# A change to a kernel

A Trainium2 kernel in Tile. Each change is traced through the code before it is run; then its result is given, and at the end why.

## The inputs

From the reference program:

~~~python
kernel_name = 'mk_prb_d1_jaxref_r4_ea2a1b'
~~~

The reference program's inputs, by name, type and shape:

~~~text
L0_attn_u: float32 [1, 2048, 1024]
L0_attn_Lambda_ri: float32 [64, 2]
L0_attn_p_ri: float32 [64, 2]
L0_attn_q_ri: float32 [64, 2]
L0_attn_Vc_ri: float32 [64, 64, 2]
L0_attn_Ct_ri: float32 [1, 64, 2]
L0_attn_Bp: float32 [64, 1]
L0_attn_D: float32 [1]
L0_attn_log_step: float32 [1]
L0_ffn_gate_Wq: int32 [2752, 512]
L0_ffn_up_Wq: int32 [2752, 512]
L0_ffn_down_Wq: int32 [1024, 1376]
L0_ffn_gate_scale: float32 [2752, 16]
L0_ffn_gate_zero: float32 [2752, 16]
L0_ffn_up_scale: float32 [2752, 16]
L0_ffn_up_zero: float32 [2752, 16]
L0_ffn_down_scale: float32 [1024, 43]
L0_ffn_down_zero: float32 [1024, 43]
~~~

## The kernel

This version passes the check below.

~~~python
import numpy as np
import concourse.bass as bass
from concourse import mybir
F16 = mybir.dt.float16
F32 = mybir.dt.float32
I32 = mybir.dt.int32
AF = mybir.ActivationFunctionType
ALU = mybir.AluOpType
PSUM = bass.MemoryType.PSUM
DRAM = bass.MemoryType.DRAM
P = 128
T = 2048
H = 1024
INTER = 2752
NPAIR = 10
NJ = 21
N_GRAN = 2 * NJ + 1 + 2 * NPAIR + 2
G_MIX = 2 * NJ
G_WD = G_MIX + 1
S4_AT = 8
BEHIND = {4: 12, 5: 15}
WD_AT = (4, 5, 6, 7, 12, 13, 14, 15, 16, 17)
XS_AT = range(10, 16)
XS_ORDER = (0, 1, 3, 4, 5, 7)
G_WP = G_WD + 2 * NPAIR
XS = 64.0
WS = 1024.0
HS = 4.0
KS = 64.0
EPS = 1e-5
OFF = np.array([64 * b + 2 * (31 - r) + n for b in range(2) for n in range(2) for r in range(32)])
PROD = {1: (0, 3), 2: (1, 1), 3: (6, 0), 4: (3, 6), 5: (2, 2), 6: (5, 5), 7: (4, 4)}
GROUPS = [(0, 4), (4, 7), (7, 10)]
class Engine:
    def __init__(self, tc, engine):
        self.tc, self.engine, self.pin = tc, engine, False
    def __getattr__(self, name):
        method = getattr(self.engine, name)
        def issue(*args, **kw):
            ins = method(*args, **kw)
            return self.tc.keep_in_program_order(ins) if self.pin else ins
        return issue
def build(nc, tc, x, xp, raw_d, sz_d, par_d, vct_d, tab_d, csrow_d, out):
    from contextlib import ExitStack
    es = ExitStack()
    with es:
        pool = lambda name, **k: es.enter_context(tc.tile_pool(name=name, **k))
        dr = pool("dr", bufs=1, space=DRAM)
        cst = pool("cst", bufs=1)
        u8 = pool("u8", bufs=14)
        hp_ = pool("h", bufs=10)
        hfp = pool("hf", bufs=3)
        psp = pool("ps", bufs=8, space=PSUM)
        XSP = [[dr.tile([P, 2, 4, 512], F16, name=f"XSP{c}{f}") for f in range(4)] for c in range(2)]
        HSP = [dr.tile([7, P, NPAIR, 1024], F16, name=f"HSP{c}") for c in range(2)]
        HPL = [dr.tile([P, 2, 3, 512], F16, name=f"HPL{c}") for c in range(2)]
        WDN = dr.tile([7, P, NPAIR, 1024], F16, name="WDN")
        WPN = dr.tile([P, 2, 2048], F16, name="WPN")
        KP = dr.tile([2, 1280], F16, name="KP")
        def htile(name):
            return hp_.tile([P, 512], F32, tag="h", name=name)
        def bank(name):
            return psp.tile([P, 512], F32, tag="ps", name=name)
        V, A = Engine(tc, nc.vector), Engine(tc, nc.scalar)
        SP, G, PE = Engine(tc, nc.sync), nc.gpsimd, nc.tensor
        warm = cst.tile([P, 1], F32, name="warm")
        G.memset(warm, 0.0)
        A.activation(warm, warm, AF.Silu)
        mhalf = cst.tile([P, 1], F32, name="mhalf")
        G.memset(mhalf, -0.5)
        xf = {}
        def xtile(cp, f):
            if (cp, f) not in xf:
                xf[cp, f] = u8.tile([P, 2, 4, 512], F16, tag="u8", name=f"x{cp}_{f}")
            return xf[cp, f]
        def split(dst, src):
            A.copy(dst[:, 0], src)
            V.tensor_tensor(dst[:, 1], src, dst[:, 0], ALU.subtract)
        def to_xt(cp, f, s, src):
            SP.dma_start_transpose(
                xtile(cp, f).rearrange("p a b c -> p (a b) c")[:, :, s * P : (s + 1) * P],
                src.rearrange("p a b -> p (a b)"),
            )
        def piece(name):
            return hfp.tile([P, 2, 2, 512], F16, tag="hf", name=name)
        xin = {}
        def fetch(*ts):
            for t in ts:
                xin[t] = u8.tile([P, 2048], F32, tag="u8", name=f"n{t}")
                SP.dma_start(xin[t][:, 0:1024], xp[t * P : (t + 1) * P, :])
        rs, los = {}, {}
        def norm_stat(t):
            st = cst.tile([P, 2, 6], F32, tag="st", bufs=3, name=f"st{t}")
            for i in range(2):
                V.bn_stats(st[:, i, :], xin[t][:, 512 * i : 512 * i + 512])
            mv = cst.tile([P, 2], F32, tag="mv", bufs=3, name=f"mv{t}")
            V.bn_aggr(mv, st)
            r = rs[t] = cst.tile([P, 2], F32, tag="rs", bufs=3, name=f"rs{t}")
            G.tensor_scalar(r[:, 0:1], mv[:, 1:2], EPS, XS**-2, ALU.add, ALU.mult)
            G.tensor_tensor(r[:, 0:1], r[:, 0:1], mhalf, ALU.pow)
            G.tensor_scalar(r[:, 1:2], mv[:, 0:1], r[:, 0:1], -1.0, ALU.mult, ALU.mult)
        def halves(t):
            pc = xin[t][:, 1024:2048].bitcast(F16).rearrange("p (a b c) -> p a b c", a=2, b=2)
            return xin[t][:, 0:1024].rearrange("p (a b) -> p a b", a=2), pc
        def norm_hi(t):
            xv, pc = halves(t)
            A.activation(xv, xv, AF.Identity, bias=rs[t][:, 1:2], scale=rs[t][:, 0:1])
            A.copy(pc[:, :, 0], xv)
        def norm_lo(t):
            xv, pc = halves(t)
            los[t] = V.tensor_tensor(pc[:, :, 1], xv, pc[:, :, 0], ALU.subtract)
            cp, c, s = t // 8, t // 4 % 2, t % 4
            for i in range(2):
                to_xt(cp, (3, 1, 7, 0)[2 * c + i], s, pc[:, i])
        def norm(t):
            norm_stat(t)
            norm_hi(t)
            norm_lo(t)
        def combine(cp, half):
            ks = slice(2 * half, 2 * half + 2)
            hl = lambda f: [xtile(cp, f)[:, i, ks, :] for i in range(2)]
            a, c = (piece(f"{n}{cp}{half}").rearrange("p a b c -> p (a b c)").bitcast(F32)
                    .rearrange("p (a b) -> p a b", a=2) for n in ("ta", "tc"))
            def put(f, src):
                d = hl(f)
                A.copy(d[0], src)
                V.tensor_tensor(d[1], src, d[0], ALU.subtract)
            (h11, l11), (h12, l12), (h21, l21), (h22, l22) = (hl(f) for f in (3, 7, 1, 0))
            V.tensor_tensor(a, h12, h11, ALU.subtract)
            V.tensor_tensor(a, a, l12, ALU.add)
            V.tensor_tensor(a, a, l11, ALU.subtract)
            put(2, a)
            V.tensor_tensor(a, h22, a, ALU.subtract)
            V.tensor_tensor(a, a, l22, ALU.add)
            put(5, a)
            V.tensor_tensor(c, h21, a, ALU.subtract)
            V.tensor_tensor(c, c, l21, ALU.add)
            put(6, c)
            V.tensor_tensor(a, a, h11, ALU.subtract)
            V.tensor_tensor(a, a, l11, ALU.subtract)
            put(4, a)
        ea = ExitStack()
        with ea:
            poola = lambda name, **k: ea.enter_context(tc.tile_pool(name=name, **k))
            wfp = poola("wf", bufs=4)
            natp = poola("nat", bufs=2)
            dqp = poola("dq", bufs=2)
            rawt = {}
            def load_raw(gi):
                raw = dqp.tile([P, 16, 32], I32, tag="raw", name=f"raw{gi}")
                ld = SP if gi < 4 or gi == G_MIX else G
                ld.dma_start(raw, raw_d[gi].rearrange("p (a b) -> p a b", a=16))
                sz = dqp.tile([P, 2, 16], F32, tag="sz", bufs=4, name=f"sz{gi}")
                ld.dma_start(sz, sz_d[gi])
                return raw, sz
            def unpack(gi):
                raw, sz = load_raw(gi) if gi not in rawt else rawt.pop(gi)
                w = dqp.tile([P, 7, 256], F32, tag="w", bufs=2, name=f"w{gi}")
                wv = w.rearrange("p a b -> p (a b)")[:, 0:1024]
                q = wv.bitcast(I32).rearrange("p (a b c) -> p a b c", a=16, b=2)
                V.tensor_scalar(q[:, :, 0, :], raw, 4, 15, ALU.logical_shift_right, ALU.bitwise_and)
                V.tensor_scalar(q[:, :, 1, :], raw, 15, None, ALU.bitwise_and)
                return w, sz
            def scale_v(w, sz):
                w3 = w.rearrange("p a b -> p (a b)")[:, 0:1024].rearrange("p (a b) -> p a b", a=16)
                bc = lambda k: sz[:, k].unsqueeze(2).to_broadcast([P, 16, 64])
                V.tensor_tensor(w3, w3.bitcast(I32), bc(1), ALU.subtract)
                V.scalar_tensor_tensor(w3, w3, WS, bc(0), ALU.mult, ALU.mult)
            def scale_a(gi, w, sz):
                wv = w.rearrange("p a b -> p (a b)")
                sc = dqp.tile([P, 2, 16], F32, tag="sc", name=f"sc{gi}")
                G.tensor_scalar(sc[:, 0], sz[:, 0], WS, None, ALU.mult)
                G.tensor_tensor(sz[:, 1], sz[:, 1], sc[:, 0], ALU.mult)
                G.tensor_scalar(sc[:, 1], sz[:, 1], -1.0, None, ALU.mult)
                for g in range(16):
                    A.activation(
                        wv[:, 64 * g : 64 * g + 64], wv[:, 64 * g : 64 * g + 64].bitcast(I32), AF.Identity,
                        bias=sc[:, 1, g : g + 1], scale=sc[:, 0, g : g + 1],
                    )
            def dequant(gi, on_act=True):
                w, sz = unpack(gi)
                if on_act:
                    scale_a(gi, w, sz)
                else:
                    scale_v(w, sz)
                return w
            def factors(gi, w, b_side):
                op = ALU.subtract if b_side else ALU.add
                V.tensor_tensor(w[:, 4], w[:, 0], w[:, 2], ALU.subtract)
                V.tensor_tensor(w[:, 2], w[:, 2], w[:, 3], op)
                if b_side:
                    V.tensor_tensor(w[:, 5], w[:, 0], w[:, 2], ALU.subtract)
                else:
                    V.tensor_tensor(w[:, 5], w[:, 2], w[:, 0], ALU.subtract)
                V.tensor_tensor(w[:, 6], w[:, 1], w[:, 5], ALU.subtract)
                nat = natp.tile([P, 7, 2, 256], F16, tag="nat", name=f"nat{gi}")
                split(nat.rearrange("p f a b -> p a f b"), w)
                return nat
            def plain_hi(gi, w):
                nat = natp.tile([P, 2, 1024], F16, tag="nat", name=f"natp{gi}")
                A.copy(nat[:, 0], w.rearrange("p a b -> p (a b)")[:, :1024])
                return nat
            def plain_lo(nat, w):
                V.tensor_tensor(nat[:, 1], w.rearrange("p a b -> p (a b)")[:, :1024], nat[:, 0], ALU.subtract)
            def plain_t(gi, nat):
                pl, tag = (hfp, "hf") if gi == G_MIX else (wfp, "wf")
                wf = pl.tile([P, 16, P], F16, tag=tag, name=f"wf{gi}")
                last[0] = SP.dma_start_transpose(wf, nat.rearrange("p a b -> p (a b)"))
                return wf
            last = [None]
            def keep_x(cp, f):
                with tc.issue_after(last[0].ins):
                    SP.dma_start(XSP[cp][f], xf[cp, (3, 1, 7, 0)[f]])
            def load_w(j):
                r = []
                for gi in (2 * j, 2 * j + 1):
                    if gi in BEHIND:
                        with tc.issue_after(los[BEHIND[gi]].ins):
                            w, sz = unpack(gi)
                        scale_a(gi, w, sz)
                    else:
                        w = dequant(gi)
                    nat = factors(gi, w, False)
                    wf = wfp.tile([P, 28, P], F16, tag="wf", name=f"wf{gi}")
                    last[0] = SP.dma_start_transpose(wf, nat.rearrange("p a b c -> p (a b c)"))
                    r.append(wf)
                return r
            def load_wd(p):
                for kq in range(2):
                    gi = G_WD + 2 * p + kq
                    nat = factors(gi, dequant(gi), True)
                    SP.dma_start(
                        WDN[:, :, p, 512 * kq : 512 * kq + 512].rearrange("f p c -> p f c"),
                        nat.rearrange("p f a b -> p f (a b)"),
                    )
            def load_wp(i):
                gi = G_WP + i
                w = dequant(gi)
                nat = plain_hi(gi, w)
                plain_lo(nat, w)
                SP.dma_start(WPN[:, i, :], nat.rearrange("p a b -> p (a b)"))
            PASS = ((0, 0), (0, 1), (1, 0))
            def plain(ps, w, cp, c, by_tile=False):
                xt = [xtile(cp, f) for f in ((3, 1), (7, 0))[c]]
                for ts in [slice(s * P, s * P + P) for s in range(4)] if by_tile else [slice(0, 512)]:
                    for k in range(8):
                        for n, (wi, xi) in enumerate(PASS):
                            PE.matmul(ps[:, ts], w(k, wi), xt[k // 4][:, xi, k % 4, ts],
                                      start=(k == 0 and n == 0), stop=(k == 7 and n == 2))
            def mix(wm, cp, c, by_tile=False):
                ps = bank(f"mix{cp}{c}")
                plain(ps, lambda k, wi: wm[:, 8 * wi + k, :], cp, c, by_tile)
                return ps
            def mix_h(cp, c, ps):
                hi = slice(64, 128)
                sa = htile(f"msa{cp}{c}")
                A.activation(sa[hi], ps[0:64], AF.Silu, scale=1.0 / (XS * WS))
                V.scalar_tensor_tensor(sa[hi], ps[hi], HS / (XS * WS), sa[hi], ALU.mult, ALU.mult)
                pc = piece(f"mpc{cp}{c}")
                A.copy(pc[hi, 0, 0], sa[hi])
                V.tensor_tensor(pc[hi, 0, 1], sa[hi], pc[hi, 0, 0], ALU.subtract)
                SP.dma_start(HPL[cp][0:64, c, 2, :], pc[hi, 0, 0])
                SP.dma_start(HPL[cp][64:128, c, 2, :], pc[hi, 0, 1])
            slots = {}
            def gate_up(j, cp, wf):
                def prod(i, ps, start, stop):
                    fa, fb = PROD[i]
                    xt = xtile(cp, fb)
                    for kt in range(4):
                        for n, (wi, xi) in enumerate(PASS):
                            PE.matmul(
                                ps, wf[kt // 2][:, 4 * fa + 2 * wi + kt % 2, :], xt[:, xi, kt, :],
                                start=(start and kt == 0 and n == 0), stop=(stop and kt == 3 and n == 2),
                                skip_group_check=not start,
                            )
                nm = f"{j}_{cp}"
                isc = 1.0 / (XS * WS)
                bA, bB = bank("A" + nm), bank("B" + nm)
                prod(1, bA, True, True)
                u2 = htile("u2_" + nm)
                A.copy(u2, bA)
                prod(6, bB, True, True)
                V.tensor_tensor(u2, bB, u2, ALU.add)
                prod(2, bA, False, True)
                sa = htile("sa_" + nm)
                A.activation(sa, bA, AF.Silu, scale=isc)
                bC = bank("C" + nm)
                prod(7, bC, True, True)
                u3 = htile("u3_" + nm)
                V.tensor_tensor(u3, bC, u2, ALU.add)
                bD = bank("D" + nm)
                prod(5, bD, True, True)
                hb = htile("hb_" + nm)
                V.tensor_tensor(hb, bD, u3, ALU.add)
                prod(4, bC, False, True)
                ha = htile("ha_" + nm)
                V.tensor_tensor(ha, bC, u2, ALU.add)
                V.scalar_tensor_tensor(ha, ha, HS * isc, sa, ALU.mult, ALU.mult)
                prod(3, bD, False, True)
                V.tensor_tensor(u2, bD, u2, ALU.add)
                A.activation(u2, u2, AF.Silu, scale=isc)
                V.scalar_tensor_tensor(hb, hb, HS * isc, u2, ALU.mult, ALU.mult)
                finish_h(j, cp, ha, hb)
            def gate_up_plain(j, cp, c, wf):
                nm = f"{j}_{cp}{c}"
                isc = 1.0 / (XS * WS)
                bg, bu = bank("g" + nm), bank("u" + nm)
                for m, ps in ((0, bg), (1, bu)):
                    plain(ps, lambda k, wi: wf[k % 4 // 2][:, 8 * wi + 4 * m + k // 4 * 2 + k % 2, :], cp, c)
                h = htile("h_" + nm)
                A.activation(h, bg, AF.Silu, scale=isc)
                V.scalar_tensor_tensor(h, bu, HS * isc, h, ALU.mult, ALU.mult)
                return h
            def finish_h(j, cp, ha, hb):
                nm = f"{j}_{cp}"
                if j == NJ - 1:
                    pc = piece("hpl" + nm)
                    split(pc[:, 0], ha)
                    split(pc[:, 1], hb)
                    SP.dma_start(HPL[cp][:, :, 0:2, :], pc)
                    return
                if j % 2 == 0:
                    slots[cp] = (ha, hb)
                    return
                s0, s2 = slots.pop(cp)
                s1, s3 = ha, hb
                pr = j // 2
                def emit(f0, srcs):
                    pc = piece(f"hf{nm}_{f0}")
                    for i, s in enumerate(srcs):
                        split(pc[:, i], s)
                    n = len(srcs)
                    SP.dma_start(
                        HSP[cp][f0 : f0 + n, :, pr, :].rearrange("f p c -> p f c"),
                        pc[:, :n].rearrange("p f a b -> p f (a b)"),
                    )
                emit(0, (s0, s1))
                s4 = htile("s4_" + nm)
                V.tensor_tensor(s4, s0, s2, ALU.subtract)
                V.tensor_tensor(s2, s2, s3, ALU.add)
                V.tensor_tensor(s0, s2, s0, ALU.subtract)
                V.tensor_tensor(s1, s1, s0, ALU.subtract)
                emit(5, (s0, s1))
                emit(2, (s2, s3))
                emit(4, (s4,))
            s4p = cst.tile([P, 208], F32, name="s4p")
            sm, wx, cf, tmp = s4p[:, 0:32], s4p[:, 32:36], s4p[:, 36:44], s4p[:, 44:46]
            sv = s4p[:, 48:112].rearrange("p (a b) -> p a b", a=8)
            w12 = s4p[:, 112:208].rearrange("p (a b) -> p a b", a=12)
            sgn, ebase = sm[:, 26:27], sm[:, 27:28]
            def s4_coefficients():
                vct = dqp.tile([P, 512], F32, tag="raw", name="s4v")
                SP.dma_start(sm[:, 0:28], par_d)
                SP.dma_start(vct[0:64, 0:257], vct_d)
                G.tensor_scalar(sm[:, 30:31], sm[:, 25:26], -1.0, None, ALU.mult)
                G.tensor_tensor(sm[:, 31:32], ebase, sm[:, 30:31], ALU.pow)
                G.tensor_scalar(sm[:, 28:29], sm[:, 31:32], 2.0, None, ALU.mult)
                G.tensor_scalar(sm[:, 29:31], sm[:, 16:18], -1.0, None, ALU.mult)
                pb = bank("s4b")
                PE.matmul(pb[:, 0:1], vct[0:64, 0:128], vct[0:64, 256:257], start=True, stop=True)
                PE.matmul(pb[:, 1:2], vct[0:64, 128:256], vct[0:64, 256:257], start=True, stop=True)
                V.tensor_tensor(wx[:, 0:1], pb[:, 0:1], sgn, ALU.mult)
                V.tensor_tensor(wx[:, 1:2], sm[:, 22:23], sgn, ALU.mult)
                V.tensor_copy(wx[:, 2:3], pb[:, 1:2])
                V.tensor_copy(wx[:, 3:4], sm[:, 23:24])
                for a in range(2):
                    ur, ui = sm[:, 18 + 2 * a : 19 + 2 * a], sm[:, 19 + 2 * a : 20 + 2 * a]
                    V.tensor_scalar(tmp, wx[:, 2:4], ui, None, ALU.mult)
                    V.scalar_tensor_tensor(cf[:, 2 * a : 2 * a + 2], wx[:, 0:2], ur, tmp, ALU.mult, ALU.add)
                    V.tensor_scalar(tmp, wx[:, 0:2], ui, None, ALU.mult)
                    V.scalar_tensor_tensor(cf[:, 4 + 2 * a : 6 + 2 * a], wx[:, 2:4], ur, tmp, ALU.mult, ALU.subtract)
            def s4_cauchy(qt):
                work = natp.tile([P, 4, 256], F32, tag="nat", name=f"s4n{qt}")
                cs, sn, di, d2 = (work[:, i] for i in range(4))
                SP.dma_start(cs, csrow_d[0, 256 * qt : 256 * qt + 256].partition_broadcast(P))
                SP.dma_start(sn, csrow_d[1, 256 * qt : 256 * qt + 256].partition_broadcast(P))
                V.tensor_scalar(sn, sn, sm[:, 28:29], None, ALU.mult)
                V.scalar_tensor_tensor(di, cs, sm[:, 30:31], sn, ALU.mult, ALU.add)
                V.tensor_scalar(cs, cs, sm[:, 29:30], None, ALU.mult)
                V.tensor_tensor(d2, di, di, ALU.mult)
                V.tensor_tensor(sn, cs, cs, ALU.mult)
                V.tensor_tensor(d2, d2, sn, ALU.add)
                V.reciprocal(d2, d2)
                V.tensor_tensor(sn[0:64], cs[0:64], d2[0:64], ALU.mult)
                V.scalar_tensor_tensor(sn[64:128], di[64:128], -1.0, d2[64:128], ALU.mult, ALU.mult)
                rr = sn.rearrange("p (a b) -> p b a", b=8)
                ps = bank(f"s4s{qt}")
                rows = slice(32 * qt, 32 * qt + 32)
                for l1 in range(8):
                    PE.matmul(ps[rows, 8 * l1 : 8 * l1 + 8], rr[:, l1, :], cf, start=True, stop=True)
                V.tensor_copy(s4p[rows, 48:112], ps[rows, 0:64])
            def s4_kernel():
                big = dqp.tile([P, 1280], F32, tag="w", name="s4a")
                tab, tab2, z = big[:, 0:512], big[:, 512:784], big[:, 784:1168]
                SP.dma_start(tab, tab_d[0])
                SP.dma_start(tab2[0:8], tab_d[1, 0:8, 0:272])
                co, si = sm[:, 0:8], sm[:, 8:16]
                S = lambda i: sv[:, :, i]
                W = lambda i: w12[:, i, :]
                tt = V.tensor_tensor
                M, AD, SB = ALU.mult, ALU.add, ALU.subtract
                tt(W(0), S(1), S(2), M)
                tt(W(2), S(5), S(6), M)
                tt(W(0), W(0), W(2), SB)
                tt(W(1), S(1), S(6), M)
                tt(W(2), S(5), S(2), M)
                tt(W(1), W(1), W(2), AD)
                tt(W(0), W(0), co, M)
                tt(W(1), W(1), co, M)
                tt(W(3), S(3), co, M)
                V.tensor_scalar(W(3), W(3), 1.0, None, AD)
                tt(W(4), S(7), co, M)
                tt(W(5), W(3), W(3), M)
                tt(W(2), W(4), W(4), M)
                tt(W(5), W(5), W(2), AD)
                V.reciprocal(W(5), W(5))
                tt(W(6), W(0), W(3), M)
                tt(W(2), W(1), W(4), M)
                tt(W(6), W(6), W(2), AD)
                tt(W(6), W(6), W(5), M)
                tt(W(6), S(0), W(6), SB)
                tt(W(7), W(1), W(3), M)
                tt(W(2), W(0), W(4), M)
                tt(W(7), W(7), W(2), SB)
                tt(W(7), W(7), W(5), M)
                tt(W(7), S(4), W(7), SB)
                tt(W(8), W(6), co, M)
                tt(W(2), W(7), si, M)
                tt(W(8), W(8), W(2), SB)
                tt(W(9), W(7), co, M)
                tt(W(2), W(6), si, M)
                tt(W(9), W(9), W(2), AD)
                py = bank("s4y")
                pk = py[0:8, 256:384]
                PE.matmul(py[0:8, 0:256], W(8), tab[:, 0:256], start=True, stop=False)
                PE.matmul(py[0:8, 0:256], W(9), tab[:, 256:512], start=False, stop=True)
                tc_, ts_ = tab2[0:8, 0:128], tab2[0:8, 128:256]
                yr, yi = py[0:8, 0:128], py[0:8, 128:256]
                zt = z[0:8, 256:384]
                tt(z[0:8, 0:128], yr, tc_, M)
                tt(zt, yi, ts_, M)
                tt(z[0:8, 0:128], z[0:8, 0:128], zt, SB)
                tt(z[0:8, 128:256], yr, ts_, M)
                tt(zt, yi, tc_, M)
                tt(z[0:8, 128:256], z[0:8, 128:256], zt, AD)
                PE.matmul(pk, tab2[0:8, 256:264], z[0:8, 0:128], start=True, stop=False)
                PE.matmul(pk, tab2[0:8, 264:272], z[0:8, 128:256], start=False, stop=True)
                k = z[:, 256:384]
                V.tensor_copy(k[0:8], pk)
                V.scalar_tensor_tensor(k[0:1, 0:1], sm[0:1, 24:25], KS, k[0:1, 0:1], M, AD)
                kh = cst.tile([8, 2, P], F16, tag="s4kh", name="s4kh")
                split(kh, k[0:8])
                zr = cst.tile([2, P], F16, tag="s4zr", name="s4zr")
                G.memset(zr, 0.0)
                SP.dma_start(KP[:, 0:128], zr)
                SP.dma_start(KP[:, 128:1152].rearrange("a (b c) -> b a c", b=8), kh)
            V.pin = A.pin = SP.pin = True
            fetch(0)
            rawt[G_MIX] = load_raw(G_MIX)
            fetch(1, 2)
            rawt[0] = load_raw(0)
            fetch(3)
            norm_stat(0)
            wq, sq = unpack(G_MIX)
            rawt[1] = load_raw(1)
            fetch(4)
            norm_hi(0)
            scale_v(wq, sq)
            norm_stat(1)
            natm = plain_hi(G_MIX, wq)
            norm_lo(0)
            plain_lo(natm, wq)
            wm = plain_t(G_MIX, natm)
            norm_hi(1)
            w0, s0 = unpack(0)
            norm_stat(2)
            norm_lo(1)
            fetch(5)
            rawt[2] = load_raw(2)
            norm_hi(2)
            w1, s1 = unpack(1)
            norm_stat(3)
            scale_v(w0, s0)
            norm_lo(2)
            rawt[3] = load_raw(3)
            fetch(6)
            norm_hi(3)
            scale_v(w1, s1)
            nat0 = plain_hi(0, w0)
            norm_lo(3)
            plain_lo(nat0, w0)
            wt = {0: [plain_t(0, nat0)]}
            fetch(7)
            nat1 = plain_hi(1, w1)
            norm_stat(4)
            plain_lo(nat1, w1)
            wt[0].append(plain_t(1, nat1))
            fetch(8)
            pm = mix(wm, 0, 0, by_tile=True)
            norm_hi(4)
            norm_stat(5)
            norm_hi(5)
            norm_lo(4)
            norm_stat(6)
            norm_hi(6)
            norm_lo(5)
            fetch(9)
            norm_stat(7)
            norm_hi(7)
            norm_lo(6)
            w2, s2 = unpack(2)
            scale_a(2, w2, s2)
            norm_lo(7)
            fetch(10, 11)
            w3, s3 = unpack(3)
            nat2 = plain_hi(2, w2)
            scale_v(w3, s3)
            plain_lo(nat2, w2)
            wt[1] = [plain_t(2, nat2)]
            nat3 = plain_hi(3, w3)
            plain_lo(nat3, w3)
            wt[1].append(plain_t(3, nat3))
            norm_stat(8)
            V.pin = A.pin = SP.pin = False
            fetch(12)
            mix_h(0, 0, pm)
            def norms(i0, i1):
                for i in range(i0, i1):
                    if i > 8:
                        norm_stat(i)
                    norm_hi(i)
                    norm_lo(i)
                    if i + 5 < 16:
                        fetch(i + 5)
            h0a = gate_up_plain(0, 0, 0, wt[0])
            mix_h(0, 1, mix(wm, 0, 1))
            finish_h(0, 0, h0a, gate_up_plain(0, 0, 1, wt[0]))
            norms(8, 12)
            h1a = gate_up_plain(1, 0, 0, wt[1])
            finish_h(1, 0, h1a, gate_up_plain(1, 0, 1, wt[1]))
            norms(12, 16)
            mix_h(1, 0, mix(wm, 1, 0))
            h0b = gate_up_plain(0, 1, 0, wt[0])
            mix_h(1, 1, mix(wm, 1, 1))
            finish_h(0, 1, h0b, gate_up_plain(0, 1, 1, wt[0]))
            wt[2] = load_w(2)
            keep_x(0, 2)
            combine(0, 0)
            combine(0, 1)
            wt[3] = load_w(3)
            keep_x(1, 2)
            combine(1, 0)
            combine(1, 1)
            h1b = gate_up_plain(1, 1, 0, wt[1])
            finish_h(1, 1, h1b, gate_up_plain(1, 1, 1, wt[1]))
            gate_up(2, 0, wt[2])
            gate_up(3, 0, wt[3])
            for j in range(2, NJ):
                if 3 <= j < NJ - 1:
                    wt[j + 1] = load_w(j + 1)
                if j > 3:
                    gate_up(j, 0, wt[j])
                if j in WD_AT:
                    load_wd(WD_AT.index(j))
                gate_up(j, 1, wt[j])
                if j == NJ - 2:
                    load_wp(0)
                    load_wp(1)
                if j in XS_AT:
                    keep_x(*divmod(XS_ORDER[j - XS_AT[0]], 4))
                if j == S4_AT:
                    s4_coefficients()
                elif S4_AT < j < S4_AT + 5:
                    s4_cauchy(j - S4_AT - 1)
                elif j == S4_AT + 5:
                    s4_kernel()
        bp = pool("b", bufs=1)
        band = bp.tile([P, 2, 1024], F16, name="band")
        for b in range(2):
            for n in range(2):
                p0 = 64 * b + 32 * n
                base = KP[:, 128 - 64 * b - 62 - n :]
                src = bass.AP(base.tensor, base.offset, [[2, 32], [base.ap[0][0], 2], [1, 1024]])
                SP.dma_start(band[p0 : p0 + 32], src)
        wp = bp.tile([P, 2, 2, 1024], F16, name="wp")
        SP.dma_start_transpose(
            wp.rearrange("p a b (c d) -> p (a b c) d", d=P), WPN.rearrange("p a b -> p (a b)")
        )
        osc = 1.0 / (HS * WS)
        def load_conv(cp):
            hpl = bp.tile([P, 2, 3, 512], F16, tag="hpl", bufs=1, name=f"hpl{cp}")
            SP.dma_start(hpl, HPL[cp])
            xc = []
            for c in range(2):
                for kh in range(2):
                    xt = bp.tile([P, 2, 4, 512], F16, tag="xc", bufs=4, name=f"xc{cp}{c}{kh}")
                    SP.dma_start(xt, XSP[cp][2 * c + kh])
                    xc.append(xt)
            return hpl, xc
        def load_factor(cp, i):
            fa, fb = PROD[i]
            wd, hh = [], []
            for g0, g1 in GROUPS:
                n = g1 - g0
                w = u8.tile([P, n, 2, 2, 256], F16, tag="u8", name=f"wd{cp}_{i}_{g0}")
                SP.dma_start_transpose(
                    w.rearrange("p n a b (c d) -> p (n a b c) d", d=P),
                    WDN[fb, :, g0:g1, :].rearrange("p n c -> p (n c)"),
                )
                wd.append(w)
                h = u8.tile([P, n, 2, 512], F16, tag="u8", name=f"hd{cp}_{i}_{g0}")
                SP.dma_start(h.rearrange("p n a b -> p n (a b)"), HSP[cp][fa, :, g0:g1, :])
                hh.append(h)
            return wd, hh
        PASS = ((0, 0), (0, 1), (1, 0))
        SEQ = (1, 2, 6, 7, 4, 5, 3)
        REST = {2: (0, 0), 4: (1, 0), 5: (1, 1), 3: (0, 1)}
        def product(ps, wd, hh, q, stop):
            for gi, (g0, g1) in enumerate(GROUPS):
                for n in range(g1 - g0):
                    for k, (hi, wi) in enumerate(PASS):
                        PE.matmul(
                            ps.rearrange("p (a b) -> p a b", a=2),
                            hh[gi][:, n, hi, q * P : (q + 1) * P], wd[gi][:, n, :, wi, :],
                            start=(g0 + n == 0 and k == 0), stop=(stop and g1 == NPAIR and n == g1 - g0 - 1 and k == 2),
                        )
        def rest(ps, hpl, xc, c, hh, q):
            again = (c, hh) == REST[5]
            ts = slice(q * P, (q + 1) * P)
            cols = slice(512 * hh, 512 * hh + 512)
            for hi, wi in PASS:
                PE.matmul(ps, hpl[:, c, hi, ts], wp[:, 0, wi, cols], start=False, stop=False, skip_group_check=again)
            PE.matmul(ps, hpl[:, c, 2, ts], wp[:, 1, 0, cols], start=False, stop=False, skip_group_check=again)
            PE.matmul(ps, hpl[0:64, c, 2, ts], wp[0:64, 1, 1, cols], start=False, stop=False, skip_group_check=again)
            nk = 8 if hh else 4
            for k in range(nk):
                c0 = max(0, P * k - 512 * hh)
                u0 = 512 * hh + c0 - P * k
                xt = xc[2 * c + k // 4]
                for n, (xi, bi) in enumerate(PASS):
                    PE.matmul(ps[:, c0:512], xt[:, xi, k % 4, ts], band[:, bi, u0 : u0 + 512 - c0],
                              start=False, stop=(k == nk - 1 and n == 2), skip_group_check=again)
        def finish(ps, u, cp, c, hh, q):
            t0 = 1024 * cp + 512 * c + P * q
            cols = slice(512 * hh, 512 * hh + 512)
            o = htile(f"o{cp}{c}{hh}{q}")
            SP.dma_start(o, x[t0 : t0 + P, cols])
            V.scalar_tensor_tensor(o, ps, osc, o, ALU.mult, ALU.add)
            V.scalar_tensor_tensor(o, u, osc, o, ALU.mult, ALU.add)
            SP.dma_start(out[t0 : t0 + P, cols], o)
        for cp in range(2):
            u2, u3 = {}, {}
            hpl = xc = None
            for i in SEQ:
                wd, hh = load_factor(cp, i)
                if i == 1:
                    hpl, xc = load_conv(cp)
                banks = {}
                for q in range(4):
                    ps = banks[q] = bank(f"o{cp}_{i}_{q}")
                    product(ps, wd, hh, q, i not in REST or i == 5)
                    if i in REST and i != 5:
                        rest(ps, hpl, xc, *REST[i], q)
                    if i == 1:
                        u2[q] = htile(f"v2_{cp}{q}")
                        A.copy(u2[q], ps)
                    elif i == 2:
                        finish(ps, u2[q], cp, 0, 0, q)
                    elif i == 6:
                        V.tensor_tensor(u2[q], ps, u2[q], ALU.add)
                    elif i == 7:
                        u3[q] = htile(f"v3_{cp}{q}")
                        V.tensor_tensor(u3[q], ps, u2[q], ALU.add)
                    elif i == 4:
                        finish(ps, u2[q] if False else u3[q], cp, 1, 0, q)
                    elif i == 5:
                        V.tensor_tensor(u2[q], ps, u2[q], ALU.add)
                    else:
                        finish(ps, u2[q], cp, 0, 1, q)
                if i == 5:
                    for q in range(4):
                        rest(banks[q], hpl, xc, *REST[5], q)
                        finish(banks[q], u3[q], cp, 1, 1, q)
def _blocks(a):
    n = a.shape[1] // P
    return a.reshape(a.shape[0], n, P)[:, :, OFF].reshape(a.shape[0], n * P)
def _packed(w):
    return w.reshape(w.shape[0], -1, 32)[:, :, ::-1]
def _granules(i):
    gq, uq, dq = (_packed(i[f"L0_ffn_{n}_Wq"]) for n in ("gate", "up", "down"))
    par = {n: (i[f"L0_ffn_{n}_scale"], i[f"L0_ffn_{n}_zero"]) for n in ("gate", "up", "down")}
    raw = np.empty((N_GRAN, P, 512), np.int32)
    sz = np.empty((N_GRAN, P, 2, 16), np.float32)
    def rows(n, q, r, kh, kq):
        g = slice(8 * kh + 4 * kq, 8 * kh + 4 * kq + 4)
        return q[r][:, g].reshape(P, 128), [a[r][:, g] for a in par[n]]
    for j in range(NJ):
        r = P * j + OFF
        for kq in range(2):
            b = [rows(n, q, r, kh, kq) for n, q in (("gate", gq), ("up", uq)) for kh in range(2)]
            raw[2 * j + kq] = np.concatenate([v[0] for v in b], 1)
            for k in range(2):
                sz[2 * j + kq, :, k] = np.concatenate([v[1][k] for v in b], 1)
    r = P * NJ + OFF[:64]
    raw[G_MIX] = np.concatenate([gq[r], uq[r]]).reshape(P, 512)
    for k in range(2):
        sz[G_MIX, :, k] = np.concatenate([par["gate"][k][r], par["up"][k][r]])
    for p in range(NPAIR):
        for kq in range(2):
            for s, (odd, hh) in enumerate(((1, 1), (1, 0), (0, 1), (0, 0))):
                for m in range(2):
                    r = P * (4 * hh + 2 * kq + m) + np.arange(P)
                    g = slice(4 * p + 2 * odd, 4 * p + 2 * odd + 2)
                    gi, c = G_WD + 2 * p + kq, 2 * s + m
                    raw[gi, :, 64 * c : 64 * c + 64] = dq[r][:, g].reshape(P, 64)
                    for k in range(2):
                        sz[gi, :, k, 2 * c : 2 * c + 2] = par["down"][k][r][:, g]
    for t, g in enumerate(((40, 41), (42, 42))):
        g = list(g)
        for hb in range(8):
            r = P * hb + np.arange(P)
            raw[G_WP + t, :, 64 * hb : 64 * hb + 64] = dq[r][:, g].reshape(P, 64)
            for k in range(2):
                sz[G_WP + t, :, k, 2 * hb : 2 * hb + 2] = par["down"][k][r][:, g]
    return raw, sz
def _tables():
    l = np.arange(H)
    csrow = np.stack([np.cos(np.pi * l / H), np.sin(np.pi * l / H)])
    a = np.arange(P)
    th = 2 * np.pi * np.outer(a, a) / P
    c, s = np.cos(th), np.sin(th)
    tab = np.zeros((2, P, 512))
    tab[0] = np.concatenate([c, s, -s, c], 1)
    tw = 2 * np.pi * np.outer(np.arange(8), a) / H
    d8 = 2 * np.pi * np.outer(np.arange(8), np.arange(8)) / 8
    tab[1, :8, :272] = np.concatenate(
        [np.cos(tw), np.sin(tw), np.cos(d8) * KS / H, -np.sin(d8) * KS / H], 1)
    small = np.zeros((P, 18))
    phi = np.pi * (np.arange(8)[None] + 8 * a[:, None]) / H
    small[:, 0:8], small[:, 8:16] = np.cos(phi), np.sin(phi)
    small[:64, 16], small[64:, 16] = 1, -1
    small[:, 17] = np.e
    return [v.astype(np.float32) for v in (csrow, tab, small)]
def kernel(**inputs):
    import concourse.bacc as _bacc
    import concourse.tile as _tile
    from concourse.bass_utils import run_bass_kernel_spmd as _run
    i = {k: np.asarray(v) for k, v in inputs.items()}
    x = i["L0_attn_u"].reshape(T, H)
    lam, p, q, vc = (i[f"L0_attn_{n}_ri"] for n in ("Lambda", "p", "q", "Vc"))
    ct = i["L0_attn_Ct_ri"].reshape(64, 2)
    both = lambda a: np.concatenate([a, a])
    raw, sz = _granules(i)
    csrow, tab, small = _tables()
    vr, vi = vc[..., 0].T, vc[..., 1].T
    wvec = np.stack([np.concatenate([p[:, 0], p[:, 1]]), np.concatenate([p[:, 1], p[:, 0]])], 1)
    dls = np.broadcast_to(np.concatenate([i["L0_attn_D"], i["L0_attn_log_step"]]), (P, 2))
    arrays = {
        "x": x,
        "xp": _blocks(x),
        "raw": raw,
        "sz": sz,
        "par": np.concatenate([small[:, 0:16], both(lam), both(np.concatenate([ct, q], 1)), wvec, dls, small[:, 16:18]], 1),
        "vct": np.concatenate([vr, vi, vi, vr, i["L0_attn_Bp"]], 1),
        "tab": tab,
        "csrow": csrow,
    }
    arrays = {k: np.ascontiguousarray(v) for k, v in arrays.items()}
    nc = _bacc.Bacc("TRN2", target_bir_lowering=False, num_devices=1)
    args = [
        nc.dram_tensor(f"in_{k}", a.shape, mybir.dt.from_np(a.dtype), kind="ExternalInput").ap()
        for k, a in arrays.items()
    ]
    out = nc.dram_tensor("out", (T, H), F32, kind="ExternalOutput").ap()
    with _tile.TileContext(nc, schedule_with_timeline_sim=True) as tc:
        build(nc, tc, *args, out)
    r = _run(nc, [{f"in_{k}": a for k, a in arrays.items()}], core_ids=[0])
    return r.results[0]["out"].reshape(1, T, H)
~~~

## The check

Each version is built for the chip and then run in the instruction-level simulator with its race detector on. The run must end, and the outputs must be finite and agree with the reference within bounds. A version can fail by a data race, a semaphore race, a deadlock, NaN or inf, wrong values, a read of memory that it has not written, or a refusal by the build. The simulator fills memory that was never written with NaN and refuses most reads of bytes that still belong to an earlier tile. Tile gives a tile its slot at its first write; tiles of one tag take their slots in the order in which the code first writes them, while other ready work may be reordered; a deadlock over slots is found when the kernel is built.

## Change 1, to the kernel above

~~~diff
--- before.py
+++ after.py
@@ -18,7 +18,7 @@
 G_MIX = 2 * NJ
 G_WD = G_MIX + 1
 S4_AT = 8
-BEHIND = {4: 12, 5: 15}
+BEHIND = {}
 WD_AT = (4, 5, 6, 7, 12, 13, 14, 15, 16, 17)
 XS_AT = range(10, 16)
 XS_ORDER = (0, 1, 3, 4, 5, 7)
@@ -203,10 +203,17 @@
             def plain_lo(nat, w):
                 V.tensor_tensor(nat[:, 1], w.rearrange("p a b -> p (a b)")[:, :1024], nat[:, 0], ALU.subtract)
             def plain_t(gi, nat):
-                pl, tag = (hfp, "hf") if gi == G_MIX else (wfp, "wf")
-                wf = pl.tile([P, 16, P], F16, tag=tag, name=f"wf{gi}")
-                last[0] = SP.dma_start_transpose(wf, nat.rearrange("p a b -> p (a b)"))
+                wf = wtile(gi)
+                last[0] = SP.dma_start_transpose(wf[:, 0:16, :], nat.rearrange("p a b -> p (a b)"))
                 return wf
+            def mix_t(nat):
+                for i in range(2):
+                    SP.dma_start_transpose(wtile(i)[:, 16:24, :], nat[:, i])
+            wft = {}
+            def wtile(gi):
+                if gi not in wft:
+                    wft[gi] = wfp.tile([P, 28, P], F16, tag="wf", name=f"wf{gi}")
+                return wft[gi]
             last = [None]
             def keep_x(cp, f):
                 with tc.issue_after(last[0].ins):
@@ -221,7 +228,7 @@
                     else:
                         w = dequant(gi)
                     nat = factors(gi, w, False)
-                    wf = wfp.tile([P, 28, P], F16, tag="wf", name=f"wf{gi}")
+                    wf = wtile(gi)
                     last[0] = SP.dma_start_transpose(wf, nat.rearrange("p a b c -> p (a b c)"))
                     r.append(wf)
                 return r
@@ -247,20 +254,20 @@
                         for n, (wi, xi) in enumerate(PASS):
                             PE.matmul(ps[:, ts], w(k, wi), xt[k // 4][:, xi, k % 4, ts],
                                       start=(k == 0 and n == 0), stop=(k == 7 and n == 2))
-            def mix(wm, cp, c, by_tile=False):
+            def mix(cp, c, by_tile=False):
                 ps = bank(f"mix{cp}{c}")
-                plain(ps, lambda k, wi: wm[:, 8 * wi + k, :], cp, c, by_tile)
+                plain(ps, lambda k, wi: wtile(wi)[:, 16 + k, :], cp, c, by_tile)
                 return ps
             def mix_h(cp, c, ps):
                 hi = slice(64, 128)
                 sa = htile(f"msa{cp}{c}")
                 A.activation(sa[hi], ps[0:64], AF.Silu, scale=1.0 / (XS * WS))
                 V.scalar_tensor_tensor(sa[hi], ps[hi], HS / (XS * WS), sa[hi], ALU.mult, ALU.mult)
-                pc = piece(f"mpc{cp}{c}")
-                A.copy(pc[hi, 0, 0], sa[hi])
-                V.tensor_tensor(pc[hi, 0, 1], sa[hi], pc[hi, 0, 0], ALU.subtract)
-                SP.dma_start(HPL[cp][0:64, c, 2, :], pc[hi, 0, 0])
-                SP.dma_start(HPL[cp][64:128, c, 2, :], pc[hi, 0, 1])
+                pc = htile(f"mpc{cp}{c}").bitcast(F16).rearrange("p (a b) -> p a b", a=2)
+                A.copy(pc[hi, 0], sa[hi])
+                V.tensor_tensor(pc[hi, 1], sa[hi], pc[hi, 0], ALU.subtract)
+                SP.dma_start(HPL[cp][0:64, c, 2, :], pc[hi, 0])
+                SP.dma_start(HPL[cp][64:128, c, 2, :], pc[hi, 1])
             slots = {}
             def gate_up(j, cp, wf):
                 def prod(i, ps, start, stop):
@@ -470,7 +477,7 @@
             natm = plain_hi(G_MIX, wq)
             norm_lo(0)
             plain_lo(natm, wq)
-            wm = plain_t(G_MIX, natm)
+            mix_t(natm)
             norm_hi(1)
             w0, s0 = unpack(0)
             norm_stat(2)
@@ -496,7 +503,7 @@
             plain_lo(nat1, w1)
             wt[0].append(plain_t(1, nat1))
             fetch(8)
-            pm = mix(wm, 0, 0, by_tile=True)
+            pm = mix(0, 0, by_tile=True)
             norm_hi(4)
             norm_stat(5)
             norm_hi(5)
@@ -533,20 +540,20 @@
                     if i + 5 < 16:
                         fetch(i + 5)
             h0a = gate_up_plain(0, 0, 0, wt[0])
-            mix_h(0, 1, mix(wm, 0, 1))
+            mix_h(0, 1, mix(0, 1))
             finish_h(0, 0, h0a, gate_up_plain(0, 0, 1, wt[0]))
             norms(8, 12)
             h1a = gate_up_plain(1, 0, 0, wt[1])
+            norms(12, 16)
             finish_h(1, 0, h1a, gate_up_plain(1, 0, 1, wt[1]))
-            norms(12, 16)
-            mix_h(1, 0, mix(wm, 1, 0))
+            combine(0, 0)
+            mix_h(1, 0, mix(1, 0))
             h0b = gate_up_plain(0, 1, 0, wt[0])
-            mix_h(1, 1, mix(wm, 1, 1))
+            keep_x(0, 2)
+            combine(0, 1)
+            mix_h(1, 1, mix(1, 1))
             finish_h(0, 1, h0b, gate_up_plain(0, 1, 1, wt[0]))
             wt[2] = load_w(2)
-            keep_x(0, 2)
-            combine(0, 0)
-            combine(0, 1)
             wt[3] = load_w(3)
             keep_x(1, 2)
             combine(1, 0)
~~~

### Trace

1. Hunks in order.
   - `BEHIND = {}`: `load_w(2)` takes the `dequant` branch for gi 4 and 5.
   - `plain_t`, `mix_t`, `wtile`: the mix weights leave tag "hf" and go into rows 16:24 of `wf0` and `wf1` (tag "wf", 4 slots). `wtile` caches one [P, 28, P] tile per gi.
   - `load_w`: `wf = wtile(gi)`.
   - `mix`, `mix_h`: operand indices change; `pc` becomes an "h" tile (10 slots) viewed as F16.
   - Pinned part: `mix_t(natm)` and `mix(0, 0, by_tile=True)`.
   - Tail: `norms(12, 16)` moves before the second plain half of j=1; `combine(0, 0)`, `keep_x(0, 2)` and `combine(0, 1)` move before `load_w(2)`.

2. Empty `BEHIND`. `gi in BEHIND` is false, so `dequant(4)` runs `unpack` and `scale_a`, the same two calls without the extra edge. That edge only delayed issue; `los[12]` produced nothing that `unpack` reads. Could earlier work hold a slot the norms need? It takes "raw", "sz", "w", "sc" and "nat" slots; the norms use "st", "mv", "rs" and "u8". `nat4` may wait in its slot for `wf4`, which waits for `wf0`; the readers of `wf0` need x tiles, PSUM and "h", never "nat". No cycle.

3. Mix layout. Formerly `wm[:, 8 * wi + k, :]` with `wm` the transpose of `nat` flattened to 2048 columns: block 8·wi+k is `nat[:, wi, 128k:128k+128]`. Now `nat[:, i]` is [P, 1024], giving 8 blocks in `wtile(i)[:, 16:24, :]`, and the read is `wtile(wi)[:, 16 + k, :]`. First: wi=0, k=0 reads row 16 of `wf0`. Middle: wi=0, k=5 reads row 21. Last: wi=1, k=7 reads row 23 of `wf1`. The same block each time.

4. Legality of the new transposes. The Trainium skill's DMA page asks for HWDGE, an SBUF destination, a 2-byte dtype, a partition count that is a multiple of 16 and 32-byte alignment. The issuer is SP, the dtype F16, partitions 128, and the offset 16·128·2 = 4096 bytes. All transposes of this kernel are issued from SP, so no second transposing stream arises.

5. Are the rows of `wf0` kept apart? `plain_t(0)` writes `wf[:, 0:16, :]`, while `mix_t` writes 16:24. `gate_up_plain` reads `8 * wi + 4 * m + k // 4 * 2 + k % 2`: at wi=1, m=1, k=7 that is 8+4+2+1 = 15. It never reaches 16. Rows 24:28 of `wf0` and rows 16:28 of `wf2`, `wf3` stay unwritten and are unread. For gi ≥ 4 the transpose has 7·2·256 = 3584 = 28·128 columns and fills the tile.

6. Order on "wf". First writes: `wf0`, `wf1` in `mix_t`, then `wf2`, `wf3` in `plain_t`, then `wf4`. `wf4` and `wf5` need the slots of `wf0` and `wf1`. Their last readers are `mix(1, 1)` and `gate_up_plain(0, 1, 1, wt[0])`, both printed before `wt[2] = load_w(2)`. No later line reads them. Closed. Tile size was already 28 rows at most, so no space grows.

7. `mix_h`. `htile` is [P, 512] F32; bitcast to F16 gives 1024 columns, split [P, 2, 512]. `A.copy(pc[hi, 0], sa[hi])` writes before the subtract reads `pc[hi, 0]`, and the two DMAs read `pc[hi, 0]` and `pc[hi, 1]`, each [64, 512], matching `HPL[cp][0:64, c, 2, :]`. Both SBUF inputs of the subtract start at partition 64, one quadrant. `.bitcast` directly on a tile, rather than on a slice, has no other use in the code; `.rearrange` directly on tiles does.

8. "h" pressure. Around the first mixes: `msa00`, `mpc00`, `h_0_00`, `msa01`, `mpc01`, `h_0_01`, `h_1_00`, `h_1_01`, `s4_1_0`: nine of ten, with msa releasing after the subtract and mpc after its DMAs. On the second pass `msa10`, `mpc10`, `h_0_10`, `msa11`, `mpc11`, `h_0_11` and then h_1 tiles follow the release of the cp=0 slots by `finish_h(1, 0)`. The long holders are two per cp. No wait on a later tile.

9. `keep_x(0, 2)` before `load_w(2)`. `last[0].ins` now comes from `plain_t(3)`, so it is not None by omission. That call was made with `SP.pin = True`, so its value is `self.tc.keep_in_program_order(ins)`. The body of that method is not printed; the wrapper returns its result in place of `ins`, which suggests the instruction itself. Left as an open build risk. The edge points backward to an earlier transpose, the one into `wf3`, which is the fourth tile of a tag with four slots and so waits for no slot; here it makes no cycle, and `x0_7` has been fully written by `norm_lo(4..7)`.

10. Does the early `combine` spoil data? It reads x0_3, x0_7, x0_1, x0_0 and writes only x0_2, x0_5, x0_6, x0_4. The later plain products of cp=1 read `x1` tiles; those of j=1, cp=0 read x0_3/1/7/0, which are not overwritten. Values hold.

11. "u8" slots (14). `norms(12, 16)` still precedes `combine(0, 0)`, so first writes keep their order: n13–n15, x1_7, x1_0, x0_2, x0_5, x0_6, x0_4: 4 + 4 + 4 = 12 live. Then x1_2 and x1_5 make 14, x1_6 takes the slot of `x0_7`, whose readers (`mix(0, 1)`, j=0 and j=1 plain, `combine(0, 0)`, `keep_x(0, 2)`, `combine(0, 1)`) are all earlier. Is it a deadlock?

12. Followed through: the blocked write is `put(4, a)` of `combine(1, 0)`. The x1_7 reads of `combine(1, 1)` need only `ta11`; with `ta10` held, "hf" has two other slots and `tc10` is freed by `put(6, c)`. The plain matmuls need banks and `wf2`, `wf3`. `keep_x(1, 2)` follows the gi=7 transpose, whose slot comes from `wf3` after those same matmuls. None depends on x1_4, and they may be reordered past it. The "hf" tag is lighter now that the mix weights and mpc left it. So the chain resolves.

13. "hf" order: four emits of `finish_h(1, 0)`, then ta00, tc00, ta01, tc01, then ta10 and on. The emits depend only on h tiles of cp=0, finished before. No inversion with `load_w`.

14. Weighing: no race, stale read or value change is found. The riskiest new access is the mix read of rows 16:24 of `wf0`/`wf1` as late as `mix(1, 1)`, closed by `wt[2] = load_w(2)` coming after it in code. The residue is step 9's return value and step 7's bitcast, both builder matters. The forecast is a pass.

Verdict before the run: it passes the check (chance of passing: 83 in 100).

### Result

The version passed the check.

## Why change 1 passed

A near version deadlocked:

~~~text
DeadlockException: Deadlock detected!
Tile x1_0_730 (needed by I-731, InstDmaTransposeAnt from kernel.py::40) is waiting for a slot of tag 'u8' of pool 'u8' (bufs=14); all of that tag's slots are held by n12_436, n13_592, n14_608, n15_624, x0_0_350, x0_1_154, x0_2_645, x0_3_152, x0_4_660, x0_5_650, x0_6_655, x1_1_590, x1_3_588, x1_7_728.
Tile wf4_994 (needed by I-995, InstDmaTransposeAnt from kernel.py::40) is waiting for a slot of tag 'wf' of pool 'wf' (bufs=4); all of that tag's slots are held by wf0_157, wf1_159, wf2_420, wf3_425.
[cut]
~~~

From that version to this one:

~~~diff
--- before.py
+++ after.py
@@ -544,15 +544,15 @@
             finish_h(0, 0, h0a, gate_up_plain(0, 0, 1, wt[0]))
             norms(8, 12)
-            combine(0, 0)
             h1a = gate_up_plain(1, 0, 0, wt[1])
             norms(12, 16)
             finish_h(1, 0, h1a, gate_up_plain(1, 0, 1, wt[1]))
+            combine(0, 0)
+            mix_h(1, 0, mix(1, 0))
+            h0b = gate_up_plain(0, 1, 0, wt[0])
             keep_x(0, 2)
             combine(0, 1)
-            mix_h(1, 0, mix(1, 0))
-            h0b = gate_up_plain(0, 1, 0, wt[0])
-            wt[2] = load_w(2)
             mix_h(1, 1, mix(1, 1))
             finish_h(0, 1, h0b, gate_up_plain(0, 1, 1, wt[0]))
+            wt[2] = load_w(2)
             wt[3] = load_w(3)
             keep_x(1, 2)
~~~

The fragile place is tag 'u8' with 14 slots. When `norms(12, 16)` starts, ten are taken: n12 to n15, x0_0, x0_1, x0_3, x0_7, x1_1 and x1_3. `norm_lo(12)` first writes x1_7 and x1_0, making 12. The n tiles then drain, leaving eight, and `combine(0, 0)` adds x0_2, x0_5, x0_6 and x0_4. The order `norms(12, 16)` before `combine(0, 0)` keeps this safe; the kernel before the change has it too.

The near version put `combine(0, 0)` first. Its four tiles made 14. The holder list lacks x0_7 and has x1_7, so x1_7 most likely took the slot of x0_7, the one x0 tile that no `prod` reads. x1_0 then had none. n12 cannot be released until its transpose into x1_0 is done. The seven listed x0 tiles wait for `gate_up`, beginning with `gate_up(2, 0, wt[2])`, which needs wf4. wf4 waits for a slot such as that of wf0, which `mix(1, 1)` and `gate_up_plain(0, 1, 1, wt[0])` read, and these need x1_0.

The deciding rule is stated under the check: a tile gets a slot at first write, in code order within a tag; the message shows only the waits and the holders. Near order with only `load_w(2)` moved: not run. The deadlock gave no program.

On a chip. No chip run of this version is shown, and a pass in the simulator leaves that open.

The trace in hindsight. The forecast was right. Step 11 decided it: "`norms(12, 16)` still precedes `combine(0, 0)`", with 4 + 4 + 4 = 12 live tiles, which recounts correctly; step 12 then freed the last slot for x1_4. Step 6 closed the wf4 wait on the right line. The pass settles the two builder doubts: the return of the pinned issue as `last[0]` in step 9, whose method body is left out, and the `.bitcast` on a tile in step 7.

To carry over. When first writes of long-lived tiles move across other first writes of the same tag, list the holders at the moved point and check that every tile needed to release one can still get a slot.
